# Block-diagonal first mix units in borrowed output slots, and a longer two-stage tensor-engine warm-up

A Trainium2 kernel in raw Bass, reviewed for correctness before it was run.

## The reference

~~~python
import numpy as np
import jax
import jax.numpy as jnp
def _softmax(x, axis=-1):
    return jax.nn.softmax(x, axis=axis)
def _gelu(x):
    return jax.nn.gelu(x, approximate=True)
def _silu(x):
    return jax.nn.silu(x)
def _sigmoid(x):
    return jax.nn.sigmoid(x)
def _layernorm(x, axis=-1, eps=1e-05):
    m = jnp.mean(x, axis=axis, keepdims=True)
    v = jnp.var(x, axis=axis, keepdims=True)
    return (x - m) / jnp.sqrt(v + eps)
def _scatter_add(tgt, idx, src, axis=0):
    return tgt.at[idx].add(src)
def _segment_sum(src, seg, n):
    return jax.ops.segment_sum(src, seg, n)
kernel_name = 'mk_rec_standalone_d1_rec_r8_c248be'
def setup_inputs(seed: int=0):
    np.random.seed(seed)
    _w = jnp.asarray
    def _rec_inputs():
        import jax
        import jax.numpy as jnp
        _rk = jax.random.key(seed)
        r_feature = -0.0002422 + 0.999987 * jax.random.normal(jax.random.fold_in(_rk, 1), (512, 200, 64), jnp.float32)
        return r_feature
    r_feature = _rec_inputs()
    def _L0_rec_setup():
        import jax, jax.numpy as jnp
        import numpy as np
        B, F, E = (256, 200, 64)
        key = jax.random.key(seed)
        k1, k2 = jax.random.split(key)
        feature = jax.random.normal(k1, (B, F, E), dtype=jnp.float32)
        weight = 0.01 * jax.random.normal(k2, (F, E, E), dtype=jnp.float32)
        return {'feature': feature, 'weight': weight}
    _L0_rec_all = _L0_rec_setup()
    _L0_rec_in = {k: v for k, v in _L0_rec_all.items() if k in ('weight',)}
    del _L0_rec_all
    return {'r_feature': r_feature, 'L0_rec_weight': _L0_rec_in['weight']}
def reference(r_feature, L0_rec_weight):
    import jax
    import jax.numpy as jnp
    def _L0_rec_ref(feature, weight):
        import jax, jax.numpy as jnp
        import numpy as np
        B, F, E = (256, 200, 64)
        bilinear = jnp.einsum('bie,ied->bid', feature, weight)
        out = jnp.einsum('bid,bjd->bij', bilinear, feature)
        return out
    y = _L0_rec_ref(r_feature, L0_rec_weight)
    return y
_drawn_inputs = setup_inputs
def setup_inputs(seed=0):
    import zlib
    import numpy as np
    out = dict(_drawn_inputs(seed))
    spreads = {}
    factors = {}
    for name, (base, spread) in spreads.items():
        noise = np.random.default_rng([zlib.crc32(name.encode()), seed]).standard_normal(out[name].shape)
        drawn = base * np.exp(spread * noise) if base else spread * noise
        out[name] = jnp.asarray(drawn.astype(out[name].dtype))
    for name, factor in factors.items():
        out[name] = (out[name] * factor).astype(out[name].dtype)
    return out
~~~

## The kernel before

This version passed the check below.

~~~python
import concourse.bass as bass
from concourse import mybir
F32 = mybir.dt.float32
BATCH, FIELDS, EMB = 512, 200, 64
GROUPS = 4
HALVES = 2
QUADS = BATCH // GROUPS // 4
HALF_SAMPLES = 2 * QUADS
CHUNK, CHUNKS = 64, 3
TAIL, TAIL_FIRST, TAIL_TILE = 8, 192, 32
PART = FIELDS // 2
PIECES = 4
PIECE_QUADS = QUADS // PIECES
X_STRIPS = 2
X_LOADS = PIECES * X_STRIPS
PART1_AFTER = (1, 2, 3, 4, 5, 6, 7, 7)
BANK = 512
BANK_PAIRS = 4
BANK_FIELDS = BANK // HALF_SAMPLES
MIX_FIELDS = 2 * BANK_FIELDS
MIX_UNITS = CHUNK // MIX_FIELDS
TILES = QUADS // 4
MIX_AFTER = (1, 3, 5, 6)
TAIL_MIX_AFTER = 6
LAST_WAITED = MIX_AFTER[(PART - CHUNK) // MIX_FIELDS]
TAIL_CHUNK = [1] * (GROUPS - 1) + [CHUNKS - 1]
TAIL_AFTER = [(2, 4)] * (GROUPS - 1) + [(5, 7)]
SLOTS = 6
WARM_UPS = 8
STRIPS = 2
STRIP_STORES = STRIPS * 16
W_OWN = FIELDS // 2
OWN_FIELDS = MIX_FIELDS // 2
W_CUTS = [OWN_FIELDS * n for n in range(MIX_UNITS)] + [CHUNK // 2, CHUNK, W_OWN]
def own_index(field):
    unit, r = divmod(field, MIX_FIELDS)
    own = min(MIX_FIELDS, FIELDS - unit * MIX_FIELDS) // 2
    return r // own, unit * OWN_FIELDS + r % own
def half_rows(h):
    return slice(h * EMB, (h + 1) * EMB)
def next_chunk(g, c):
    return (g, c + 1) if c + 1 < CHUNKS else (g + 1, 0)
def walk(score, tail, mix, tail_mix):
    n = 0
    for m in range(MIX_UNITS):
        mix(n, 0, 0, m)
        n += 1
    for g in range(GROUPS):
        for c in range(CHUNKS):
            for t in range(TILES):
                for u in range(2):
                    score(n, g, c, t, u)
                    n += 1
                if c == TAIL_CHUNK[g] and t in TAIL_AFTER[g]:
                    tail(n, g, TAIL_AFTER[g].index(t))
                    n += 1
                to, chunk = next_chunk(g, c)
                if t in MIX_AFTER and to < GROUPS:
                    mix(n, to, chunk, MIX_AFTER.index(t))
                    n += 1
                if c == 0 and t == TAIL_MIX_AFTER:
                    tail_mix(n, g)
                    n += 1
def count_copies():
    copies, readers, number, tiles = [], [], {}, []
    def add(n, act, dve, banks, *key):
        a, d = copies[-1] if copies else (0, 0)
        copies.append((a + act, d + dve))
        readers.append(banks)
        number[key] = n
    def score(n, g, c, t, u):
        add(n, u == 0, u == 1, ((u,), (u,)), "score", g, c, t, u)
        if u == 1:
            tiles.append(("score", g, c, t))
    def tail(n, g, e):
        add(n, e == 0, e == 1, ((e,), (e,)), "tail", g, e)
        if e == 1:
            tiles.append(("tail", g))
    def mix(n, g, c, m):
        add(n, 1 if m % 2 == 0 else 2, 2 if m % 2 == 0 else 1, ((m % 2,), (1 - m % 2,)), "mix", g, c, m)
    def tail_mix(n, g):
        add(n, 1, 1, ((0, 1), ()), "tail_mix", g)
    walk(score, tail, mix, tail_mix)
    return copies, readers, number, tiles
COPIES, READERS, NUMBER, OUT_TILES = count_copies()
TILE_OF = {tile: k for k, tile in enumerate(OUT_TILES)}
def build(nc, x, weight, out, out_tail):
    sb = lambda name, shape: nc.alloc_sbuf_tensor(name, shape, F32)
    w_sb = sb("w_sb", [128, 2, W_OWN, EMB])
    x_sb = sb("x_sb", [128, 3, QUADS, PART, 2])
    mixed = sb("mixed", [128, 2, QUADS, CHUNK, 2])
    tails = sb("tails", [128, QUADS, 2 * TAIL_TILE // (2 * TAIL), HALVES, TAIL])
    tile = sb("tile", [128, SLOTS, 2, HALVES, 2 * FIELDS])
    psum = nc.alloc_psum_tensor("psum", [128, 2 * BANK_PAIRS, BANK], F32)
    sem = nc.alloc_semaphore
    zeroed = sem("zeroed")
    w_loaded = [sem(f"w_loaded{n}") for n in range(len(W_CUTS) - 1)]
    w_crossed = [sem("w_crossed_act"), sem("w_crossed_dve"), sem("w_crossed_pool")]
    part0_loaded = [sem(f"part0_loaded{b}") for b in range(2)]
    part1_loaded = [sem(f"part1_loaded{p}") for p in range(PIECES)]
    unit_ready = sem("unit_ready")
    copied = [sem("copied_act"), sem("copied_dve")]
    slot_out = [sem(f"slot_out{s}") for s in range(SLOTS)]
    def x_piece(n):
        p, i = divmod(n, X_STRIPS)
        return p, slice(i, None, X_STRIPS), slice(p * PIECE_QUADS, (p + 1) * PIECE_QUADS)
    def load_part0(eng, g, n):
        p, strip, quads = x_piece(n)
        eng.dma_start(x_sb[strip, 2 * (g % 2), quads], x[g, 0, strip, quads]).then_inc(part0_loaded[g % 2], 16)
    def load_part1(eng, g, n):
        p, strip, quads = x_piece(n)
        eng.dma_start(x_sb[strip, 1, quads], x[g, 1, strip, quads]).then_inc(part1_loaded[p], 16)
    with nc.Block() as block:
        @block.sync
        def _(sp):
            def load_w(n):
                own = slice(W_CUTS[n], W_CUTS[n + 1])
                sp.dma_start(w_sb[:, 0, own, :], weight[:, own, :]).then_inc(w_loaded[n], 16)
            load_w(0)
            for n in range(X_LOADS):
                load_part0(sp, 0, n)
            for n in range(1, MIX_UNITS):
                load_w(n)
            for n in range(X_LOADS):
                load_part1(sp, 0, n)
            for n in range(MIX_UNITS, len(W_CUTS) - 1):
                load_w(n)
            for k, (kind, g, *rest) in enumerate(OUT_TILES):
                to = out_tail[g] if kind == "tail" else out[g, rest[0], rest[1]]
                for e in range(2):
                    n = NUMBER[("tail", g, e) if kind == "tail" else ("score", g, *rest, e)]
                    sp.wait_ge(copied[e], COPIES[n][e])
                    if k == len(OUT_TILES) - 1:
                        sp.dma_start(to[:, e], tile[:, k % SLOTS, e]).then_inc(slot_out[k % SLOTS], 16)
                if k < len(OUT_TILES) - 1:
                    for i in range(STRIPS):
                        sp.dma_start(to[i::STRIPS], tile[i::STRIPS, k % SLOTS]).then_inc(slot_out[k % SLOTS], 16)
                if kind == "score" and g + 1 < GROUPS:
                    c, t = rest
                    if c == 0:
                        load_part0(sp, g + 1, t)
                    if c == CHUNKS - 1:
                        for n in range(X_LOADS):
                            if PART1_AFTER[n] == t:
                                load_part1(sp, g + 1, n)
            for s in range(SLOTS):
                sp.wait_ge(slot_out[s], STRIP_STORES * len(range(s, len(OUT_TILES), SLOTS)))
        @block.gpsimd
        def _(pool):
            nc.gpsimd.memset(tails[:], 0.0).then_inc(zeroed, 1)
            done = 0
            units = list(range(MIX_UNITS, CHUNKS * MIX_UNITS))
            for unit in units[:MIX_UNITS] + [CHUNKS * MIX_UNITS] + units[MIX_UNITS:]:
                own = slice(unit * OWN_FIELDS, min((unit + 1) * OWN_FIELDS, W_OWN))
                pool.wait_ge(w_loaded[MIX_UNITS if unit < 2 * MIX_UNITS else MIX_UNITS + 1], 16)
                for h in range(HALVES):
                    if done:
                        pool.wait_ge(w_crossed[2], done)
                    nc.gpsimd.tensor_copy(w_sb[half_rows(h), 1, own, :], w_sb[half_rows(1 - h), 0, own, :]).then_inc(
                        w_crossed[2], 1)
                    done += 1
        @block.tensor
        def _(pe):
            def wait_bank(n, b):
                old = n - BANK_PAIRS
                if old >= 0:
                    for e in READERS[old][b]:
                        if b == 0 or e not in READERS[old][0]:
                            pe.wait_ge(copied[e], COPIES[old][e])
            def wait_copies(n):
                for e in range(2):
                    pe.wait_ge(copied[e], COPIES[n][e])
            def wait_part0(g):
                pe.wait_ge(part0_loaded[g % 2], 16 * X_LOADS * (g // 2 + 1))
            def wait_part1(g, p):
                pe.wait_ge(part1_loaded[p], 16 * X_STRIPS * (g + 1))
            def w_field(h, field):
                own, place = own_index(field)
                return w_sb[half_rows(h), 0 if own == h else 1, place, :]
            def x_field(g, h, field):
                part = 1 if field >= PART else 2 * (g % 2)
                return x_sb[half_rows(h), part, :, field % PART, :]
            def x_sample(g, h, quad, pair):
                return x_sb[half_rows(h), g % 2:g % 2 + 2, quad, :, pair]
            def mix(n, g, c, m):
                first = c * CHUNK + m * MIX_FIELDS
                if c == 0 and m == 0:
                    wait_part0(g)
                if g == 0 and c == 0:
                    pe.wait_ge(w_loaded[m], 16)
                    for e in range(2):
                        pe.wait_ge(w_crossed[e], m + 1)
                elif g == 0:
                    pe.wait_ge(w_crossed[2], 2 * ((c - 1) * MIX_UNITS + m + 1 + (c > 1)))
                if first <= PART < first + MIX_FIELDS:
                    for p in range(4 * LAST_WAITED // PIECE_QUADS + 1, PIECES):
                        wait_part1(g, p)
                bank = n % BANK_PAIRS * 2
                for r in range(BANK_FIELDS):
                    for swap in range(2):
                        field = first + swap * BANK_FIELDS + r
                        if r == 0:
                            wait_bank(n, swap)
                        for h in range(HALVES):
                            last = nc.tensor.matmul(
                                psum[half_rows(h ^ swap), bank + swap, r * HALF_SAMPLES:(r + 1) * HALF_SAMPLES],
                                w_field(h, field), x_field(g, h, field), start=True, stop=True)
                last.then_inc(unit_ready, 1)
            def warm_up():
                pe.wait_ge(zeroed, 1)
                zeros = tails[:, 0:8].rearrange("p q b h r -> p (q b h r)")
                for _ in range(WARM_UPS):
                    nc.tensor.matmul(psum[:, 2 * BANK_PAIRS - 1, :], zeros[:, 0:128], zeros, start=True, stop=True)
            def tail_mix(n, g):
                wait_bank(n, 0)
                if g == 0:
                    pe.wait_ge(w_crossed[2], 2 * (MIX_UNITS + 1))
                for r in range(TAIL):
                    for h in range(HALVES):
                        last = nc.tensor.matmul(
                            psum[half_rows(h), n % BANK_PAIRS * 2, r * HALF_SAMPLES:(r + 1) * HALF_SAMPLES],
                            w_field(h, TAIL_FIRST + r), x_field(g, h, TAIL_FIRST + r),
                            start=True, stop=True)
                last.then_inc(unit_ready, 1)
            def score(n, g, c, t, u):
                if t == 0 and u == 0:
                    wait_copies(NUMBER["mix", g, c, MIX_UNITS - 1])
                if c == 0 and u == 0 and t <= LAST_WAITED and 4 * t % PIECE_QUADS == 0:
                    wait_part1(g, 4 * t // PIECE_QUADS)
                for a in range(2):
                    quad = 4 * t + 2 * u + a
                    for pair in range(2):
                        for h in range(HALVES):
                            if a == 0 and pair == 0:
                                wait_bank(n, h)
                            last = nc.tensor.matmul(
                                psum[half_rows(pair), n % BANK_PAIRS * 2 + h, a * FIELDS:(a + 1) * FIELDS],
                                mixed[half_rows(h), (CHUNKS * g + c) % 2, quad, :, pair],
                                x_sample(g, h, quad, pair), start=True, stop=True)
                last.then_inc(unit_ready, 1)
            def tail(n, g, e):
                if e == 0:
                    pe.wait_ge(zeroed, 1)
                    wait_copies(NUMBER["tail_mix", g])
                for half_unit in range(2):
                    wait_bank(n, half_unit)
                    for piece in range(2):
                        for pair in range(2):
                            for column in range(4):
                                quad = 16 * e + 8 * half_unit + 4 * piece + column
                                weights = tails[:, quad].rearrange("p b h r -> p (b h r)")
                                last = nc.tensor.matmul(
                                    psum[column * TAIL_TILE:(column + 1) * TAIL_TILE,
                                         n % BANK_PAIRS * 2 + half_unit, piece * FIELDS:(piece + 1) * FIELDS],
                                    weights[:, pair * TAIL_TILE:(pair + 1) * TAIL_TILE],
                                    x_sb[:, g % 2:g % 2 + 2, quad, :, pair], start=pair == 0, stop=pair == 1)
                last.then_inc(unit_ready, 1)
            warm_up()
            walk(score, tail, mix, tail_mix)
        def copies(eng, copy, engine):
            def copy_tile(n, k):
                if k >= SLOTS:
                    eng.wait_ge(slot_out[k % SLOTS], STRIP_STORES * (k // SLOTS))
                bank = n % BANK_PAIRS * 2
                copy(tile[:, k % SLOTS, engine], psum[:, bank:bank + 2, 0:2 * FIELDS]).then_inc(copied[engine], 1)
            def score(n, g, c, t, u):
                if u == engine:
                    eng.wait_ge(unit_ready, n + 1)
                    copy_tile(n, TILE_OF["score", g, c, t])
            def tail(n, g, e):
                if e == engine:
                    eng.wait_ge(unit_ready, n + 1)
                    copy_tile(n, TILE_OF["tail", g])
            def mix(n, g, c, m):
                eng.wait_ge(unit_ready, n + 1)
                swap = (m + engine) % 2
                source = psum[:, n % BANK_PAIRS * 2 + swap, :].rearrange(
                    "p (r q s) -> p q r s", r=BANK_FIELDS, q=QUADS)
                first = m * MIX_FIELDS + swap * BANK_FIELDS
                to = mixed[:, (CHUNKS * g + c) % 2, :, first:first + BANK_FIELDS, :]
                if swap:
                    for h in range(HALVES):
                        copy(to[half_rows(h)], source[half_rows(1 - h)]).then_inc(copied[engine], 1)
                else:
                    copy(to, source).then_inc(copied[engine], 1)
            def tail_mix(n, g):
                eng.wait_ge(unit_ready, n + 1)
                eng.wait_ge(zeroed, 1)
                source = psum[half_rows(engine), n % BANK_PAIRS * 2, :].rearrange(
                    "p (r q b) -> p q b r", r=TAIL, q=QUADS)
                copy(tails[half_rows(engine), :, 0:4:3, engine, :], source).then_inc(copied[engine], 1)
            for n in range(MIX_UNITS):
                own = slice(n * OWN_FIELDS, (n + 1) * OWN_FIELDS)
                eng.wait_ge(w_loaded[n], 16)
                copy(w_sb[half_rows(engine), 1, own, :], w_sb[half_rows(1 - engine), 0, own, :]).then_inc(
                    w_crossed[engine], 1)
            walk(score, tail, mix, tail_mix)
        @block.scalar
        def _(act):
            copies(act, nc.scalar.copy, 0)
        @block.vector
        def _(dve):
            copies(dve, nc.vector.tensor_copy, 1)
def kernel(r_feature, L0_rec_weight):
    import numpy as np
    import concourse.bacc as bacc
    from concourse.bass_utils import run_bass_kernel_spmd
    x = np.asarray(r_feature).reshape(GROUPS, HALVES, QUADS, 2, 2, PART, EMB)
    x = np.ascontiguousarray(x.transpose(0, 4, 1, 6, 2, 5, 3)).reshape(GROUPS, 2, HALVES * EMB, QUADS, PART, 2)
    w = np.empty((HALVES, EMB, W_OWN, EMB), np.float32)
    for field in range(FIELDS):
        own, place = own_index(field)
        w[own, :, place] = np.asarray(L0_rec_weight)[field]
    w = w.reshape(HALVES * EMB, W_OWN, EMB)
    nc = bacc.Bacc("TRN2", target_bir_lowering=False, num_devices=1)
    args = [nc.dram_tensor("x_dram", x.shape, F32, kind="ExternalInput").ap(),
            nc.dram_tensor("w_dram", w.shape, F32, kind="ExternalInput").ap()]
    shapes = {"out_dram": (GROUPS, CHUNKS, TILES, 128, 2, HALVES, 2 * FIELDS),
              "out_tail_dram": (GROUPS, 128, 2, HALVES, 2 * FIELDS)}
    args += [nc.dram_tensor(n, s, F32, kind="ExternalOutput").ap() for n, s in shapes.items()]
    build(nc, *args)
    r = run_bass_kernel_spmd(nc, [{"x_dram": x, "w_dram": w}], core_ids=[0]).results[0]
    rows = r["out_dram"].reshape(GROUPS, CHUNKS, TILES, 2, CHUNK, 2, HALVES, 2, FIELDS)
    rows = rows.transpose(0, 6, 2, 5, 7, 3, 1, 4, 8).reshape(GROUPS, HALVES, HALF_SAMPLES, TAIL_FIRST, FIELDS)
    tail = r["out_tail_dram"].reshape(GROUPS, 4, 2, HALVES, TAIL, 2, 2, 2, FIELDS)
    tail = tail.transpose(0, 3, 5, 6, 7, 1, 2, 4, 8).reshape(GROUPS, HALVES, HALF_SAMPLES, TAIL, FIELDS)
    whole = np.concatenate([rows, tail], axis=3)
    whole[1::2] = np.concatenate([whole[1::2, ..., PART:], whole[1::2, ..., :PART]], axis=-1)
    return whole.reshape(BATCH, FIELDS, FIELDS)
~~~

## The change

The first two mix units of group 0 now use 128x128 block-diagonal weights, so one full-array matmul per field handles both sample halves and the result needs no cross-half copy out of PSUM. ScalarE and VectorE copy the weights onto the diagonal and GpSimd zeroes the blocks beside it. The storage is borrowed from output slots 3 to 5, which are idle at that point. The warm-up becomes ten long zero matmuls followed by sixty short 64x64 ones, so that the array stays busy until the first inputs land.

~~~diff
--- before.py
+++ after.py
@@ -25,9 +25,11 @@
 LAST_WAITED = MIX_AFTER[(PART - CHUNK) // MIX_FIELDS]
 TAIL_CHUNK = [1] * (GROUPS - 1) + [CHUNKS - 1]
 TAIL_AFTER = [(2, 4)] * (GROUPS - 1) + [(5, 7)]
 SLOTS = 6
-WARM_UPS = 8
+LONG_WARM_UPS, SHORT_WARM_UPS = 10, 60
+DIAGONALS = 2
+DIAGONAL_SLOT = 3
 STRIPS = 2
 STRIP_STORES = STRIPS * 16
 W_OWN = FIELDS // 2
 OWN_FIELDS = MIX_FIELDS // 2
@@ -39,8 +41,10 @@
 def half_rows(h):
     return slice(h * EMB, (h + 1) * EMB)
 def next_chunk(g, c):
     return (g, c + 1) if c + 1 < CHUNKS else (g + 1, 0)
+def is_diagonal(g, c, m):
+    return g == 0 and c == 0 and m < DIAGONALS
 def walk(score, tail, mix, tail_mix):
     n = 0
     for m in range(MIX_UNITS):
         mix(n, 0, 0, m)
@@ -76,8 +80,11 @@
         add(n, e == 0, e == 1, ((e,), (e,)), "tail", g, e)
         if e == 1:
             tiles.append(("tail", g))
     def mix(n, g, c, m):
+        if is_diagonal(g, c, m):
+            add(n, 1, 1, ((0,), (1,)), "mix", g, c, m)
+            return
         add(n, 1 if m % 2 == 0 else 2, 2 if m % 2 == 0 else 1, ((m % 2,), (1 - m % 2,)), "mix", g, c, m)
     def tail_mix(n, g):
         add(n, 1, 1, ((0, 1), ()), "tail_mix", g)
     walk(score, tail, mix, tail_mix)
@@ -90,11 +97,15 @@
     x_sb = sb("x_sb", [128, 3, QUADS, PART, 2])
     mixed = sb("mixed", [128, 2, QUADS, CHUNK, 2])
     tails = sb("tails", [128, QUADS, 2 * TAIL_TILE // (2 * TAIL), HALVES, TAIL])
     tile = sb("tile", [128, SLOTS, 2, HALVES, 2 * FIELDS])
+    diagonal = tile[:, DIAGONAL_SLOT:SLOTS].rearrange("p s u h c -> p (s u h c)")
+    diagonal = diagonal[:, 0:DIAGONALS * MIX_FIELDS * 2 * EMB].rearrange("p (f c) -> p f c", c=2 * EMB)
     psum = nc.alloc_psum_tensor("psum", [128, 2 * BANK_PAIRS, BANK], F32)
     sem = nc.alloc_semaphore
     zeroed = sem("zeroed")
+    beside_zeroed = sem("beside_zeroed")
+    on_diagonal = [sem("on_diagonal_act"), sem("on_diagonal_dve")]
     w_loaded = [sem(f"w_loaded{n}") for n in range(len(W_CUTS) - 1)]
     w_crossed = [sem("w_crossed_act"), sem("w_crossed_dve"), sem("w_crossed_pool")]
     part0_loaded = [sem(f"part0_loaded{b}") for b in range(2)]
     part1_loaded = [sem(f"part1_loaded{p}") for p in range(PIECES)]
@@ -115,12 +126,13 @@
         def _(sp):
             def load_w(n):
                 own = slice(W_CUTS[n], W_CUTS[n + 1])
                 sp.dma_start(w_sb[:, 0, own, :], weight[:, own, :]).then_inc(w_loaded[n], 16)
-            load_w(0)
+            for n in range(DIAGONALS):
+                load_w(n)
             for n in range(X_LOADS):
                 load_part0(sp, 0, n)
-            for n in range(1, MIX_UNITS):
+            for n in range(DIAGONALS, MIX_UNITS):
                 load_w(n)
             for n in range(X_LOADS):
                 load_part1(sp, 0, n)
             for n in range(MIX_UNITS, len(W_CUTS) - 1):
@@ -147,8 +159,11 @@
                 sp.wait_ge(slot_out[s], STRIP_STORES * len(range(s, len(OUT_TILES), SLOTS)))
         @block.gpsimd
         def _(pool):
             nc.gpsimd.memset(tails[:], 0.0).then_inc(zeroed, 1)
+            for h in range(HALVES):
+                beside = slice((1 - h) * EMB, (2 - h) * EMB)
+                nc.gpsimd.memset(diagonal[half_rows(h), :, beside], 0.0).then_inc(beside_zeroed, 1)
             done = 0
             units = list(range(MIX_UNITS, CHUNKS * MIX_UNITS))
             for unit in units[:MIX_UNITS] + [CHUNKS * MIX_UNITS] + units[MIX_UNITS:]:
                 own = slice(unit * OWN_FIELDS, min((unit + 1) * OWN_FIELDS, W_OWN))
@@ -185,8 +200,21 @@
             def mix(n, g, c, m):
                 first = c * CHUNK + m * MIX_FIELDS
                 if c == 0 and m == 0:
                     wait_part0(g)
+                if is_diagonal(g, c, m):
+                    if m == 0:
+                        pe.wait_ge(beside_zeroed, HALVES)
+                    for e in range(2):
+                        pe.wait_ge(on_diagonal[e], 2 * (m + 1))
+                    for bank in range(2):
+                        for r in range(BANK_FIELDS):
+                            field = first + bank * BANK_FIELDS + r
+                            last = nc.tensor.matmul(
+                                psum[:, n % BANK_PAIRS * 2 + bank, r * HALF_SAMPLES:(r + 1) * HALF_SAMPLES],
+                                diagonal[:, field, :], x_sb[:, 0, :, field, :], start=True, stop=True)
+                    last.then_inc(unit_ready, 1)
+                    return
                 if g == 0 and c == 0:
                     pe.wait_ge(w_loaded[m], 16)
                     for e in range(2):
                         pe.wait_ge(w_crossed[e], m + 1)
@@ -208,10 +236,15 @@
                 last.then_inc(unit_ready, 1)
             def warm_up():
                 pe.wait_ge(zeroed, 1)
                 zeros = tails[:, 0:8].rearrange("p q b h r -> p (q b h r)")
-                for _ in range(WARM_UPS):
-                    nc.tensor.matmul(psum[:, 2 * BANK_PAIRS - 1, :], zeros[:, 0:128], zeros, start=True, stop=True)
+                bank = 2 * BANK_PAIRS - 1
+                for _ in range(LONG_WARM_UPS):
+                    nc.tensor.matmul(psum[:, bank, :], zeros[:, 0:128], zeros, start=True, stop=True)
+                for k in range(SHORT_WARM_UPS):
+                    h, to = k % 2, half_rows(k // 2 % 2)
+                    nc.tensor.matmul(psum[to, bank, 0:EMB], zeros[half_rows(h), 0:EMB], zeros[half_rows(h), 0:EMB],
+                                     start=True, stop=True)
             def tail_mix(n, g):
                 wait_bank(n, 0)
                 if g == 0:
                     pe.wait_ge(w_crossed[2], 2 * (MIX_UNITS + 1))
@@ -272,8 +305,14 @@
                     eng.wait_ge(unit_ready, n + 1)
                     copy_tile(n, TILE_OF["tail", g])
             def mix(n, g, c, m):
                 eng.wait_ge(unit_ready, n + 1)
+                if is_diagonal(g, c, m):
+                    first = m * MIX_FIELDS + engine * BANK_FIELDS
+                    source = psum[:, n % BANK_PAIRS * 2 + engine, :].rearrange(
+                        "p (r q s) -> p q r s", r=BANK_FIELDS, q=QUADS)
+                    copy(mixed[:, 0, :, first:first + BANK_FIELDS, :], source).then_inc(copied[engine], 1)
+                    return
                 swap = (m + engine) % 2
                 source = psum[:, n % BANK_PAIRS * 2 + swap, :].rearrange(
                     "p (r q s) -> p q r s", r=BANK_FIELDS, q=QUADS)
                 first = m * MIX_FIELDS + swap * BANK_FIELDS
@@ -291,8 +330,14 @@
                 copy(tails[half_rows(engine), :, 0:4:3, engine, :], source).then_inc(copied[engine], 1)
             for n in range(MIX_UNITS):
                 own = slice(n * OWN_FIELDS, (n + 1) * OWN_FIELDS)
                 eng.wait_ge(w_loaded[n], 16)
+                if n < DIAGONALS:
+                    block = slice(engine * EMB, (engine + 1) * EMB)
+                    for of in range(HALVES):
+                        fields = slice(n * MIX_FIELDS + of * OWN_FIELDS, n * MIX_FIELDS + (of + 1) * OWN_FIELDS)
+                        copy(diagonal[half_rows(engine), fields, block], w_sb[half_rows(of), 0, own, :]).then_inc(
+                            on_diagonal[engine], 1)
                 copy(w_sb[half_rows(engine), 1, own, :], w_sb[half_rows(1 - engine), 0, own, :]).then_inc(
                     w_crossed[engine], 1)
             walk(score, tail, mix, tail_mix)
         @block.scalar
~~~

## The check

The check is the build for the chip, then a run in the instruction-level simulator with its race detector on. The run must end, and the outputs must be finite and agree with the reference within bounds. The ways it can end:

A. it passes
B. a data race: two accesses to the same memory (SBUF, PSUM or DRAM) that nothing orders, a PSUM bank conflict among them
C. a semaphore race: a wait that different increments can meet, or an increment or clear that is not ordered with a wait and can change what the wait sees
D. deadlock or hang: instructions wait on each other for ever, whether the build finds the cycle, the simulator stops, or the run times out
E. NaN or inf turns up in an output or on the way
F. wrong values: finite, but they differ from the reference by more than the check allows
G. a read of memory that was never written or still holds another tile's data, or an access out of bounds
H. the build refuses the kernel: no space, an operand or instruction that the hardware rules do not allow, or a check of the builder such as low-precision accumulation
I. the chip stops the program with an error

## The review, before the run

**Short warm-ups, PSUM bank 7 (least trusted).** `h, to = k % 2, half_rows(k // 2 % 2)` gives (row half, column half) = (0,0), (1,0), (0,1), (1,1), and so on, all into `psum[to, bank, 0:EMB]`.
- Matmuls k=0 and k=1 use different row tiles but write the same bank and the same partitions, with no wait between them.
- The Trainium skill's PSUM page says different row tiles may not write one bank and quadrant at once, and reports an error on silicon at four or more columns. Here there are 64.
- Older code avoids this: `score` uses `bank + h`, and `mix` pairs `h ^ swap` with `bank + swap`.
- Every value is zero, and unit 3 later rewrites bank 7 with `start=True`, so no output can change. The risk in the check is that the race detector treats row tiles of one engine as unordered. Program order on one queue may satisfy it, and the code does not settle this.

**Diagonal storage.** Slots 3 to 5 hold 3·1600 = 4800 floats per partition, and 2·16·128 = 4096 are used. Rows of half h get columns `h*64..` from engine h and the other 64 columns from the Pool memset. All 32 fields by 128 columns by 128 partitions are written before use. The Pool and copy regions interleave but are disjoint. ACT and DVE already interleave writes in `mixed` the same way.

**Contents.** `fields` for `of` is n·16 + of·8, and `own_index` maps those fields to half `of`, places 8n to 8n+7. The source `w_sb[half_rows(of), 0, own, :]` therefore matches. The matmul yields W[field].T x for both halves in their own partitions, with columns ordered (r, q, s) as the copy expects.

**Ordering of the diagonal.**
- Each engine raises `on_diagonal` twice per unit, in order. PE waits for 2, then 4.
- `beside_zeroed` receives exactly two increments in all and is waited for at 2, so no other increments can satisfy the wait.
- Slot 3 is first written as a tile at k=3, with no `slot_out` wait. That copy waits for `unit_ready >= n + 1`, far beyond 2, so PE has finished both diagonal units. Pool, ACT and DVE writes precede it through PE's waits.

**Weights read later.** PE no longer waits for `w_loaded[0]` and `w_loaded[1]` directly. ACT and DVE wait for them before raising `on_diagonal`, so the order is transitive, as it already was through Pool for later pieces. The crossed copies of units 0 and 1 still happen. PE's `w_crossed[e] >= 3` at m=2 covers them before group 1 reads them.

**PSUM and `copied` counts.** Units 0 and 1 use banks 0 to 3 for the first time, so skipping `wait_bank` is safe. `READERS` is ((0,),(1,)) and the copies read bank + engine, which agrees. The cumulative counts (1,1), (2,2), (3,4), (5,5) equal the actual increments. `wait_copies` before the first score uses 5 and 5. ACT and DVE read different banks, after the whole unit has finished.

**Deadlock.** ACT and DVE fill the diagonal before any wait on PE, and depend only on DMA. Pool's memsets wait for nothing. SP issues both required weight pieces before the x loads. No cycle appears.

**Shapes and names.** The output is 64 columns, the moving operand is (32, 2), and the weights are [128,128] fp32. The first 32 fields lie inside part 0. The local `block` in `copies` does not touch the decorators. SBUF allocation is unchanged, and three semaphores are added.

**Numerics.** The extra products are exact zeros times finite x, in fp32.

Everything that feeds an output closes. The open matter is how strictly the detector judges the zero matmuls.

A 56%, B 36%, C 2%, D 1%, E 1%, F 1%, G 1%, H 2%, I 0%.
Forecast: A.

## The result

The version failed with a data race.

~~~text
RaceCondition: Serialization hazard (Pool instruction with Q7 core 4 writing SBUF partitions 64-79 then Pool instruction with Q7 core 0 writing SBUF partitions 64-79): the earlier instruction is Pool instruction #5 and engine Pool is only synchronized with Pool instructions through #4 when the current instruction issues; two Q7 cores both reading, or both writing, the same 16 SBUF partitions at the same time can corrupt data and hang the Pool engine (seen on trn2 hardware). Make the Pool engine wait for the earlier instruction's completion before it issues the current one.
Earlier instruction:
I-530 :  PL Memset out=[dt.float32@tails_set:[[2048, 128], [1, 2048]]] mode=Const constant=0  update:S[zeroed]++1
Current instruction:
I-532 :  PL Memset out=[dt.float32@tile_set+619200:[[9600, 64], [128, 32], [1, 64]]] mode=Const constant=0  update:S[beside_zeroed]++1
~~~

## The repair

A later version passed the same check. Against the failing version:

~~~diff
--- before.py
+++ after.py
@@ -103,7 +103,7 @@
     psum = nc.alloc_psum_tensor("psum", [128, 2 * BANK_PAIRS, BANK], F32)
     sem = nc.alloc_semaphore
     zeroed = sem("zeroed")
-    beside_zeroed = sem("beside_zeroed")
+    diagonal_zeroed = sem("diagonal_zeroed")
     on_diagonal = [sem("on_diagonal_act"), sem("on_diagonal_dve")]
     w_loaded = [sem(f"w_loaded{n}") for n in range(len(W_CUTS) - 1)]
     w_crossed = [sem("w_crossed_act"), sem("w_crossed_dve"), sem("w_crossed_pool")]
@@ -160,9 +160,7 @@
         @block.gpsimd
         def _(pool):
             nc.gpsimd.memset(tails[:], 0.0).then_inc(zeroed, 1)
-            for h in range(HALVES):
-                beside = slice((1 - h) * EMB, (2 - h) * EMB)
-                nc.gpsimd.memset(diagonal[half_rows(h), :, beside], 0.0).then_inc(beside_zeroed, 1)
+            nc.gpsimd.memset(diagonal, 0.0).then_inc(diagonal_zeroed, 1)
             done = 0
             units = list(range(MIX_UNITS, CHUNKS * MIX_UNITS))
             for unit in units[:MIX_UNITS] + [CHUNKS * MIX_UNITS] + units[MIX_UNITS:]:
@@ -202,8 +200,6 @@
                 if c == 0 and m == 0:
                     wait_part0(g)
                 if is_diagonal(g, c, m):
-                    if m == 0:
-                        pe.wait_ge(beside_zeroed, HALVES)
                     for e in range(2):
                         pe.wait_ge(on_diagonal[e], 2 * (m + 1))
                     for bank in range(2):
@@ -237,13 +233,11 @@
             def warm_up():
                 pe.wait_ge(zeroed, 1)
                 zeros = tails[:, 0:8].rearrange("p q b h r -> p (q b h r)")
-                bank = 2 * BANK_PAIRS - 1
                 for _ in range(LONG_WARM_UPS):
-                    nc.tensor.matmul(psum[:, bank, :], zeros[:, 0:128], zeros, start=True, stop=True)
+                    nc.tensor.matmul(psum[:, 0, :], zeros[:, 0:128], zeros, start=True, stop=True)
                 for k in range(SHORT_WARM_UPS):
-                    h, to = k % 2, half_rows(k // 2 % 2)
-                    nc.tensor.matmul(psum[to, bank, 0:EMB], zeros[half_rows(h), 0:EMB], zeros[half_rows(h), 0:EMB],
-                                     start=True, stop=True)
+                    rows = zeros[half_rows(0), 0:EMB]
+                    nc.tensor.matmul(psum[half_rows(k % 2), 0, 0:EMB], rows, rows, start=True, stop=True)
             def tail_mix(n, g):
                 wait_bank(n, 0)
                 if g == 0:
@@ -333,6 +327,7 @@
                 eng.wait_ge(w_loaded[n], 16)
                 if n < DIAGONALS:
                     block = slice(engine * EMB, (engine + 1) * EMB)
+                    eng.wait_ge(diagonal_zeroed, 1)
                     for of in range(HALVES):
                         fields = slice(n * MIX_FIELDS + of * OWN_FIELDS, n * MIX_FIELDS + (of + 1) * OWN_FIELDS)
                         copy(diagonal[half_rows(engine), fields, block], w_sb[half_rows(of), 0, own, :]).then_inc(
~~~

## Which parts matter

Each of these was run through the same check:

- only the part of the repair at lines 205 to 206 (from `if m == 0:`) of the failing version: failed with a data race, as before
- only the part of the repair at lines 240 to 246 (from `bank = 2 * BANK_PAIRS - 1`) of the failing version: failed with a data race, as before
- the repair without its part at lines 240 to 246 (from `bank = 2 * BANK_PAIRS - 1`) of the failing version: failed with a data race ("PsumBankConflict: PSUM bank conflict (core 0): PE WRITE(psum) and the earlier PE WRITE(psum) both use PSUM bank 7, partitions 0-31, and nothing orders them: the earlier instruction is PE instruction #11 and engine PE is only synchronized with PE instructions through #0. PSUM collision: two Tensor Engine matmuls from different row tiles (stationary operands at SBUF partitions 0 and 64, tiling mode 64x64) write the same PSUM bank quadrant (partitions 0-63 and 0-63) without ordering. The PE array runs different row tiles of one tiling mode concurrently; on ")
- the repair without its part at lines 336 to 336 (from `for of in range(HALVES):`) of the failing version: failed with a data race ("RaceCondition: Single-core race (core 0) / WRITE(tile) without proper synchronization with prior op WRITE(tile) which is Pool instruction #6, but this WRITE is only synchronized with Pool instructions through #4. / Prior Instruction I-531 :  PL Memset out=[dt.float32@tile_set+4800:[[9600, 128], [1, 4096]]] mode=Const constant=0  update:S[diagonal_zeroed]++1")

## Why

**The fault.** It lies in three consecutive Pool instructions with no wait between them:

- `nc.gpsimd.memset(tails[:], 0.0).then_inc(zeroed, 1)`
- the loop body `nc.gpsimd.memset(diagonal[half_rows(h), :, beside], 0.0).then_inc(beside_zeroed, 1)` for h=0
- the same line for h=1

The first is I-530 in the message: 128 partitions of 2048 floats, which is 32·4·2·8, the whole of `tails`.

The current instruction, I-532, is the h=1 trip. Its offset is 619200 = 64·9600 + 4800. That is partition 64, slot 3 (3·1600 = 4800), column 0, and `beside` for h=1 is columns 0 to 63. Its 64 partitions are therefore 64 to 127.

The two memsets share no byte, so this is not the ordinary kind of race. The message is about the Q7 cores. In the memset that starts at partition 0, core 4 writes partitions 64-79. In the one that starts at partition 64, the detector has core 0 write 64-79. Nothing makes Pool wait for I-530: Pool "is only synchronized with Pool instructions through #4", and I-530 is #5. Two cores may then write the same 16 partitions at once.

The h=0 memset starts at partition 0, as `tails` does, and no hazard is reported for it.

The earlier kernel kept clear of this. Its Pool copies alternate between halves, and from the second copy on each is preceded by `pool.wait_ge(w_crossed[2], done)`.

**What removes it.** The repair replaces the loop with `nc.gpsimd.memset(diagonal, 0.0).then_inc(diagonal_zeroed, 1)`. This memset covers all 128 partitions from partition 0, so its cores divide the partitions as in the `tails` memset. It cures the condition that the message names. It does not just hide it. No run isolates this edit, but the full repair passes, and the two runs that keep it while lacking another part fail elsewhere.

The merged memset also covers the blocks that ScalarE and VectorE fill. It therefore needs the new `eng.wait_ge(diagonal_zeroed, 1)`. Without that wait the run fails on WRITE(tile) against I-531, the merged memset. That line pays for the merge; it is not a cure for the original message.

Removing PE's `beside_zeroed` wait at lines 205 to 206 goes with the merge, which drops that semaphore. PE needs no replacement, because `on_diagonal` is now raised after `diagonal_zeroed` has been met. Alone, that part still failed as before.

**A second fault behind the first.** The repair without its warm-up part fails with PsumBankConflict in bank 7. Row tiles at SBUF partitions 0 and 64 both write partitions 0-63. The first such pair is k=0 and k=1 of `h, to = k % 2, half_rows(k // 2 % 2)`. The repair reads only `half_rows(0)` and alternates the output half, which leaves one row tile. The warm-up part alone still failed as before, so it is no cure for the reported hazard.

**Smaller repair.** A `pool.wait_ge(zeroed, 1)` before the h=1 memset, as the message advises, would keep the two half memsets and need no new wait on ScalarE or VectorE. Not run. The warm-up would still need its own repair.

**Not settled.** The move of the warm-up from bank 7 to bank 0 was never tested apart from the single row tile. How the detector assigns cores in general is known only from this one message.

## On a chip

By the tool message, it could do harm: two Q7 cores writing the same 16 partitions at once "can corrupt data and hang the Pool engine (seen on trn2 hardware)"; no run on a chip is shown. The warm-up fault would also do harm: the Trainium skill's PSUM page reports error 1004 on silicon when different row tiles write one bank and quadrant with four or more fp32 columns, and the warm-up writes 64.

## The review in hindsight

The review missed the reported fault. It wrote "Pool and copy regions interleave but are disjoint" and, under deadlock, "Pool's memsets wait for nothing." Both statements are true, but they compare Pool with the other engines; Pool was never compared with itself.

The printed code held a cue. The older Pool copies write alternating halves with no data dependency between neighbours, yet each after the first waits on `w_crossed[2]`. The new memsets change start partition with no such wait. The skill's GPSIMD Engine Reference warns that consecutive Pool instructions are no barrier between cores. Its fixed map of core k to partitions 16k to 16k+15 would not by itself predict core 0 on 64-79, so the exact clash was hard to derive, but the missing wait was visible.

The review did find the second fault, at the right lines, and cited the rule it breaks, then still chose A. The step "Program order on one queue may satisfy it" set an assumption against a rule it had just cited. That doubt alone should have given B.

## What to carry to other kernels

When a change adds GpSimd instructions, list them in queue order with their start partitions. If one starts at another partition than an earlier one that has not been waited for, and both write (or both read) the same 16-partition groups, add a wait, even when the bytes are disjoint; the repair here instead gave both the same partition span. A Pool instruction that reads bytes which a different core wrote in an earlier one needs a wait or an explicit drain too, whatever the spans. In tensor-engine filler work, check the row tile and output bank of neighbouring matmuls as strictly as in real work, because zero operands do not lift the rule. After widening a memset to cure one hazard, check again every engine that reads or writes inside the widened area.
